# A change to a kernel

A Trainium2 kernel in raw Bass. Each change is traced through the code before it is run; then its result is given, and at the end why.

## The inputs

From the reference program:

~~~python
kernel_name = 'mk_decoder_preln_d1_seqx_r8_5c9738'
~~~

The reference program's inputs, by name, type and shape:

~~~text
x: float32 [4, 512, 128]
ctx_1024: float32 [4, 77, 128]
L0_attn_Wu: float32 [256, 128]
L0_attn_bu: float32 [256]
L0_attn_Wv: float32 [256, 128]
L0_attn_bv: float32 [256]
L0_attn_Wo: float32 [128, 256]
L0_attn_bo: float32 [128]
L0_attn_zero: float32 [8, 1]
L0_attn_pos: float32 [8, 255]
L0_xattn_Wq: float32 [128, 16, 64]
L0_xattn_Wk: float32 [128, 16, 64]
L0_xattn_Wv: float32 [128, 16, 64]
L0_xattn_Wo: float32 [16, 64, 128]
L0_xattn_proj: float32 [128, 64]
L0_ffn_router_w: float32 [8, 128]
L0_ffn_w_gate: float32 [8, 256, 128]
L0_ffn_w_up: float32 [8, 256, 128]
L0_ffn_w_down: float32 [8, 128, 256]
~~~

## The kernel

This version passes the check below. Parts that the changes do not touch are left out, as marked.

~~~python
import concourse.bass as bass
from concourse import mybir
from contextlib import ExitStack
F32 = mybir.dt.float32
F32R = mybir.dt.float32r
BF16 = mybir.dt.bfloat16
I32 = mybir.dt.int32
U32 = mybir.dt.uint32
ALU = mybir.AluOpType
ACT = mybir.ActivationFunctionType
AX = mybir.AxisListType
P = 128
NB = 4
POS = 512
TPB = POS // P
TILES = NB * TPB
D1 = 256
MH, MHD = 8, 32
CTX = 77
H, DH, M = 16, 64, 128
HA = P + 2
G = 4
NG = H // G
UNITS = H // 2
LAG = 3
E, HID = 8, 256
TOKENS = NB * POS
TOPK = 2
CAP = TOKENS
ROW = P + 2
PAD_ROW = E * CAP
BLOCKS = 40
RUN = TOPK * TOKENS // P + E - 1
RING = 8
XRING = 16
WRING = 8
AHEAD = 4
EARLY = 2 * RING
LATE = BLOCKS - EARLY
EBITS = 3
LN_EPS = 1e-5
RMS_EPS = 1e-8
RELU_EPS = 1e-3
RATIO = float(M) ** -0.5
NO_DEST = TOPK * TOKENS
def decoder_kernel(nc, x, ctxT, wuv, bu, bv, woaT, bo, coef, wk, wv, wq, wo, projT, router, wgu, wd,
                   out, xs, ys):
    with ExitStack() as ctx:
        def sb(name, shape, dt=F32, stack=ctx):
            return stack.enter_context(nc.sbuf_tensor(name, shape, dt))
        def sem(name):
            return ctx.enter_context(nc.semaphore(name))
        X = sb("X", [P, TILES, P])
# ... lines 54 to 60 left out
        kvw_sb = sb("kvw_sb", [P, NB, H * HA])
        router_sb = sb("router_sb", [P, E])
        y2 = sb("y2", [P, TPB, P])
        ident = sb("ident", [P, P])
        stats = sb("stats", [P, TILES, 6])
        moments = sb("moments", [P, TILES, 2])
        moments_b = sb("moments_b", [P, TPB, 2])
        rstd = sb("rstd", [P, TPB])
        l_diff = sb("l_diff", [P, TPB])
        var_eps = sb("var_eps", [P, TPB])
        p_mhalf = sb("p_mhalf", [P, TILES])
        iota_e = sb("iota_e", [P, E])
        tri = sb("tri", [P, E, E])
        before = sb("before", [P, P], BF16)
        ones_bf = sb("ones_bf", [P, P], BF16)
        dest = sb("dest", [P, NB, TOPK, TPB], I32)
        seq = sb("seq", [1, LATE])
        cap_e = sb("cap_e", [1, E])
        t_used = sb("t_used", [1, E + 1])
        pad_row = sb("pad_row", [P, ROW])
        base = sb("base", [P, E])
        table = sb("table", [1, BLOCKS], I32)
        word_of = sb("word_of", [1, BLOCKS // RING], I32)
        shifts = sb("shifts", [1, BLOCKS // RING, RING])
        with ExitStack() as first:
            def sa(name, shape, dt=F32):
                return sb(name, shape, dt, first)
            wuv_sb = sa("wuv_sb", [P, 2 * D1])
            projT_sb = sa("projT_sb", [P, 2 * M])
            wk_sb = sa("wk_sb", [P, H // 2, P])
            wv_sb = sa("wv_sb", [P, H // 2, P])
            wq_sb = sa("wq_sb", [P, H // 2, P])
            wo_sb = sa("wo_sb", [P, H // 2, 2 * P])
            warm = sa("warm", [P, POS], BF16)
            key_hi = sa("key_hi", [P, H * M], F32R)
            key_lo = sa("key_lo", [P, H * M], F32R)
            wvo_hi = sa("wvo_hi", [P, H * P], F32R)
            wvo_lo = sa("wvo_lo", [P, H * P], F32R)
            ctxT_sb = sa("ctxT_sb", [P, NB * CTX])
            ctxT_hi = sa("ctxT_hi", [P, NB * CTX], F32R)
            ctxT_lo = sa("ctxT_lo", [P, NB * CTX], F32R)
            kp = sa("kp", [CTX, 2, G * M])
            vw = sa("vw", [CTX, 2, G, HA])
            bias_v = sa("bias_v", [P, 2])
            bias_u = sa("bias_u", [P, 2])
            coef_sb = sa("coef_sb", [P, 2, NB])
            xn = sa("xn", [P, TPB, P])
            xnT = sa("xnT", [P, POS])
            v_hist = sa("v_hist", [P, NB, 2, POS])
            u_sb = sa("u_sb", [P, 2, POS])
            ln1 = sa("ln1", [P, 9, TILES])
            p_half = sa("p_half", [P, TILES])
            p_mone = sa("p_mone", [P, TILES])
        V_EPS, RSTD, STD, RMS, INV, SCALE, ONE_RSTD, NEG_SHIFT, SHIFT = range(9)
        wd_sb = sb("wd_sb", [P, E, HID])
        rows = sb("rows", [P, TOPK, TPB, ROW])
        y3T = sb("y3T", [P, POS])
        l_inv = sb("l_inv", [P, TPB])
        l_silu = sb("l_silu", [P, TPB])
        top_v = sb("top_v", [P, TPB, 8])
        top_i = sb("top_i", [P, TPB, 8], U32)
# ... lines 122 to 137 left out
        t_sum = sb("t_sum", [1, 2, LATE])
        t_tmp = sb("t_tmp", [1, E])
        wgu_sb = sb("wgu_sb", [P, WRING, 2 * HID])
        xb = sb("xb", [P, XRING, ROW])
        xT = sb("xT", [P, 2, P])
        silu_g = sb("silu_g", [P, 2, HID])
        hid = sb("hid", [P, 2, HID])
        yo = sb("yo", [P, XRING, P])
        with ExitStack() as second:
            def sc(name, shape, dt=F32):
                return sb(name, shape, dt, second)
            relu_z = sc("relu_z", [P, 2, POS])
            q = sc("q", [P, 4, POS])
            rden = sc("rden", [P, 2, TPB])
        y_back = sb("y_back", [P, NB, TOPK, POS])
        bank = [ctx.enter_context(nc.psum_tensor(f"bank{i}", [P, POS], F32)) for i in range(2)]
        num = ctx.enter_context(nc.psum_tensor("num", [P, TPB, POS], F32))
        bank += [num[:, i, :] for i in range(4)]
        bank += [ctx.enter_context(nc.psum_tensor(f"bank{i}", [P, POS], F32)) for i in (6, 7)]
        bank = [b if i in (2, 3, 4, 5) else b[:, :] for i, b in enumerate(bank)]
        uv_bank, kv_bank, ks_bank, o_bank, t_bank = bank[0:2], bank[2:4], bank[4:6], bank[6], bank[7]
        fold_bank = uv_bank + ks_bank
        z_bank = bank[0:2]
        ld_x = [sem(f"ld_x{n}") for n in range(NB)]
        ld_proj, ld_ctx, ld_wuv = map(sem, ("ld_proj", "ld_ctx", "ld_wuv"))
        ld_wk = [sem(f"ld_wk{g}") for g in range(NG)]
        ld_wvo = [sem(f"ld_wvo{i}") for i in range(2)]
        ld_wq = sem("ld_wq")
        warm_set, apart = sem("warm_set"), sem("apart")
        ld_bias, ld_small, ld_biaso, ld_woa, ld_wd = map(sem, ("ld_bias", "ld_small", "ld_biaso", "ld_woa", "ld_wd"))
        ld_wgu = [sem(f"ld_wgu{j}") for j in range(WRING)]
        filled = sem("filled")
        waits_passed = sem("waits_passed")
        consts = sem("consts")
        stats_done = sem("stats_done")
        moments_done = sem("moments_done")
        ln1_step = sem("ln1_step")
        ctx_hi_done, ctx_lo_done = sem("ctx_hi_done"), sem("ctx_lo_done")
        wk_full, wk_hi_done, wk_lo_done = sem("wk_full"), sem("wk_hi_done"), sem("wk_lo_done")
        wvo_full, wvo_hi_done, wvo_lo_done = sem("wvo_full"), sem("wvo_hi_done"), sem("wvo_lo_done")
        wq_full, wq_hi_done, wq_lo_done = sem("wq_full"), sem("wq_hi_done"), sem("wq_lo_done")
        xn_done, shortcut_done, biased = sem("xn_done"), sem("shortcut_done"), sem("biased")
        uv_full, uv_evac = sem("uv_full"), sem("uv_evac")
        kp_full, kp_done, vw_full, vw_done = sem("kp_full"), sem("kp_done"), sem("vw_full"), sem("vw_done")
        ks_full, ks_free = sem("ks_full"), sem("ks_free")
        t_full, t_free = sem("t_full"), sem("t_free")
        conv_step, o_prod = sem("conv_step"), sem("o_prod")
        o_full, o_free = sem("o_full"), sem("o_free")
        ln2_stats, ln2_moments, ln2_step, y2_done, y2T_hi_done = map(sem, ("ln2_stats", "ln2_moments", "ln2_step", "y2_done", "y2T_hi_done"))
        z_full, relu_done, q_done = map(sem, ("z_full", "relu_done", "q_done"))
        num_done, rden_done, att_done = sem("num_done"), sem("rden_done"), sem("att_done")
        tb_full = sem("tb_full")
        ln3_stats, ln3_moments, ln3_step, y3_done, y3T_done, y3_twice = map(
            sem, ("ln3_stats", "ln3_moments", "ln3_step", "y3_done", "y3T_done", "y3_twice"))
        logits_full, silu_w_done, rank_full = sem("logits_full"), sem("silu_w_done"), sem("rank_full")
        route = sem("route")
        dest_done, sent = sem("dest_done"), sem("sent")
# ... lines 195 to 204 left out
        def t_job(kind, n):
            order = [("xn", 0)]
            for m in range(1, NB):
                order += [("xn", m), ("y2", m - 1)]
            order += [("y2", NB - 1)]
            return order.index((kind, n))
        def split_matmul(ps, a_hi, a_lo, b_hi, b_lo, start=True, stop=True):
            nc.tensor.matmul(ps, a_hi, b_hi, start=start, stop=False)
            nc.tensor.matmul(ps, a_hi, b_lo, start=False, stop=False)
            return nc.tensor.matmul(ps, a_lo, b_hi, start=False, stop=stop)
        def batch(t, n):
            return t[:, n, :] if isinstance(n, int) else t[:, bass.ds(n, 1), :].rearrange("p a c -> p (a c)")
        def tile_of(n, t):
            return X[:, TPB * n + t, :] if isinstance(n, int) else \
                X[:, bass.ds(n * TPB + t, 1), :].rearrange("p a c -> p (a c)")
        xs_blocks = xs.rearrange("(a p) c -> p a c", p=P)
        x_view = x.rearrange("n (t p) d -> n p t d", p=P)
        out_view = out.rearrange("n (t p) d -> n p t d", p=P)
        ys_view = ys.rearrange("(n p a) d -> n p (a d)", n=NB, p=P)
        FILL_ROWS = xs_blocks.shape[1]
        CONSTS = 18 + RING
        WARM = 6
        PE_MIXER, PE_Y2, ACT_Y2, DVE_Y2, POOL_LN2 = 2, 6, 6, 3, 2
        POOL_NORM = 3
        SCATTER = (10, 11, 12, 13)
        DVE_NORM = 0
        DVE_ROUTE = (3, 3, 3, 3, 3, 4, 4, 4)
        DVE_TABLE = 5
        ACT_Y3 = 5
        ACT_SECOND = 8
        PE_Y3, PE_LOGITS, PE_RANKS = 5, 6, 8
        ROUTE_STEPS = 21
        TAKEN_STEP, DIFF_STEP = 11, 13
        NEVER_ZERO = -1e-30
        FILLS = 3 * 16
        ROWS_EARLY, WORDS_EARLY, USED, ROWS_LATE, WORDS_LATE = 11, 14, 19, 32, 35
        LN1_STEPS = 10
        gu_bank, tx_bank, dn_bank = bank[0:2], bank[2:4], bank[4:6]
        def wait_past(eng, semaphore, value):
            if not isinstance(value, int) or value > 0:
                eng.wait_ge(semaphore, value)
        def over_batches(eng, body, end):
            body(0, None)
            for n in range(1, NB):
                body(n, n - 1)
            end()
        def wait_alone(eng, semaphore, value):
            eng.wait_ge(semaphore, value)
            if not isinstance(value, int):
                eng.sem_inc(waits_passed, 1)
        def pipeline(eng, stages, window=None, beside=None, late=None, moved=()):
            depth = max(lag for lag, _ in stages)
            def tick(i, j):
                for lag, fn in stages:
                    s = i * RING + (j - lag)
                    if 0 <= s < RUN and (fn, s) not in moved:
                        fn(s, (j - lag) % RING, i + (j - lag) // RING, *((j - lag,) if window else ()))
            for i in range(BLOCKS // RING):
                if late and i == EARLY // RING:
                    late()
                if window:
                    window(i)
                for j in range(RING):
                    tick(i, j)
                    for step in (beside or {}).get(i * RING + j, ()):
                        step()
            if window:
                window(BLOCKS // RING)
            for j in range(depth):
                tick(BLOCKS // RING, j)
        @block.sync
        def _(sp):
            for g in range(NG):
                part = slice(G // 2 * g, G // 2 * (g + 1))
                sp.dma_start(wk_sb[:, part, :], wk[:, part, :]).then_inc(ld_wk[g], 16)
            for i in range(2):
                part = slice(G * i, G * (i + 1))
                sp.dma_start(wv_sb[:, part, :], wv[:, part, :]).then_inc(ld_wvo[i], 16)
                sp.dma_start(wo_sb[0:DH, part, 0:P], wo[0:DH, part, :]).then_inc(ld_wvo[i], 16)
                sp.dma_start(wo_sb[DH:P, part, P:2 * P], wo[DH:P, part, :]).then_inc(ld_wvo[i], 16)
            sp.dma_start(wuv_sb[:, :], wuv).then_inc(ld_wuv, 16)
            sp.dma_start(X[:, TPB:2 * TPB, :], x_view[1, :, :, :]).then_inc(ld_x[1], 16)
            for dst, src in ((bias_v[:, :], bv), (bias_u[:, :], bu)):
                sp.dma_start(dst, src).then_inc(ld_bias, 16)
            sp.dma_start(wq_sb[:, :, :], wq).then_inc(ld_wq, 16)
            for n in range(2, NB):
                sp.dma_start(X[:, TPB * n:TPB * (n + 1), :], x_view[n, :, :, :]).then_inc(ld_x[n], 16)
            for dst, src in ((coef_sb[:, :, :], coef), (router_sb[:, :], router)):
                sp.dma_start(dst, src).then_inc(ld_small, 16)
            sp.dma_start(bias_o[:, :], bo).then_inc(ld_biaso, 16)
            sp.dma_start(woa_sb[:, :, :], woaT).then_inc(ld_woa, 16)
            sp.wait_ge(consts, CONSTS)
            for a in range(0, FILL_ROWS, 43):
                sp.dma_start(xs_blocks[:, a:a + 43, :],
                             pad_row[:, :].unsqueeze(1).broadcast_to([P, 43, ROW])).then_inc(filled, 16)
            sp.wait_ge(wq_lo_done, NG)
            sp.wait_ge(o_full, NB)
            sp.wait_ge(ks_free, UNITS * NB)
            sp.dma_start(wd_sb[:, :, :], wd).then_inc(ld_wd, 16)
            rows_at = {}
            wgu_rows = wgu.rearrange("e p c -> (e p c)").rearrange("(r c) -> r c", r=E * CAP)
            def read_rows(first, last):
                for s in range(first, last):
                    rows_at[s] = sp.value_load(table[0:1, s:s + 1]).with_bounds(min_val=0, max_val=PAD_ROW)
            def load_rows(s):
                if s >= XRING:
                    sp.wait_ge(y_sent[s % XRING], s // XRING * 16)
                sp.dma_start(xb[:, s % XRING, :], xs[bass.ds(rows_at[s], P), :]).then_inc(ld_xb[s % XRING], 16)
            def load_weights(s):
                if s >= WRING:
                    sp.wait_ge(gu_full, s - WRING + 1)
                at = (rows_at[s] & ((E - 1) * CAP)).with_bounds(min_val=0, max_val=(E - 1) * CAP)
                sp.dma_start(wgu_sb[:, s % WRING, :], wgu_rows[bass.ds(at, CAP), :].rearrange("(p a) c -> p (a c)", p=P)
                             ).then_inc(ld_wgu[s % WRING], 16)
# ... lines 319 to 352 left out
        def _(pool):
            g = nc.gpsimd
            made = []
            def const(ins):
                ins.then_inc(consts, 1)
                made.append(ins)
# ... lines 359 to 367 left out
            const(g.iota(dest[:, :, :, :], [[POS * TOPK, NB], [TPB, TOPK], [1, TPB]], base=0, channel_multiplier=TOPK * TPB))
            const(g.iota(iota_e[:, :], [[1, E]], base=0, channel_multiplier=0, allow_small_or_imprecise_dtypes=True))
            pool.wait_ge(consts, 11)
            const(g.affine_select(out=ident[:, :], in_=ident[:, :], compare_op=ALU.not_equal, fill=1.0,
# ... lines 372 to 378 left out
            for j in range(RING):
                const(g.memset(shifts[:, :, j:j + 1], float(1 << EBITS * j)))
            const(g.iota(cap_e[:, :], [[CAP, E]], base=0, channel_multiplier=0, allow_small_or_imprecise_dtypes=True))
            const(g.memset(t_used[:, :], 0.0))
            assert len(made) == CONSTS
            g.iota(seq[:, :], [[1, LATE]], base=0, channel_multiplier=0,
                   allow_small_or_imprecise_dtypes=True).then_inc(ln1_step, 1)
            g.iota(base[:, :], [[CAP, E]], base=0, channel_multiplier=0,
                   allow_small_or_imprecise_dtypes=True).then_inc(ln1_step, 1)
            def ln1_chain(tiles, before):
                mean, var = moments[:, tiles, 0], moments[:, tiles, 1]
# ... lines 390 to 405 left out
            def scales(n):
                pool.wait_ge(moments_done, TPB * (n + 1))
                ln1_chain(slice(TPB * n, TPB * (n + 1)), LN1_STEPS * n + 2)
            scales(0)
            def ln_rstd(var_ap, step_sem, count):
                g.tensor_scalar(var_eps[:, :], var_ap, LN_EPS, None, ALU.add).then_inc(step_sem, 1)
                pool.wait_ge(step_sem, count + 1)
                g.tensor_tensor(rstd[:, :], var_eps[:, :], p_mhalf[:, 0:TPB], ALU.pow).then_inc(step_sem, 1)
            def ln2(n):
                pool.wait_ge(ln2_moments, TPB * (n + 1))
                ln_rstd(moments_b[:, :, 1], ln2_step, 2 * n)
# ... lines 417 to 436 left out
            def third_norm(m):
                wait_alone(pool, ln3_moments, m * TPB + TPB)
                g.tensor_scalar(var_eps[:, :], moments_b[:, :, 1], LN_EPS, None, ALU.add).then_inc(ln3_step, 1)
                if not isinstance(m, int) or m > 0:
                    wait_alone(pool, sent, m * 16 * TOPK * TPB)
                pool.wait_ge(ln3_step, m * 2 + 1)
                g.tensor_tensor(rstd[:, :], var_eps[:, :], p_mhalf[:, 0:TPB], ALU.pow).then_inc(ln3_step, 1)
                g.tensor_copy(rows[:, :, :, P].bitcast(I32),
                              batch4(dest, m).rearrange("p a k t -> p (a k) t")).then_inc(dest_done, 1)
            def batch4(t, m):
                return t[:, m:m + 1, :, :] if isinstance(m, int) else t[:, bass.ds(m, 1), :, :]
            def scatter(m, t):
                if t == 0:
                    pool.wait_ge(dest_done, m + 1)
                    pool.sem_inc(waits_passed, 1)
                    wait_alone(pool, y3_twice, m + 1)
                    wait_alone(pool, route, m * ROUTE_STEPS + ROUTE_STEPS + 1)
                for k in range(TOPK):
                    g.indirect_dma_start(
                        out=xs, out_offset=bass.IndirectOffsetOnAxis(ap=slot_i[:, t, k:k + 1], axis=0),
                        in_=rows[:, k, t, :], in_offset=None).then_inc(sent, 16)
            def attention(n, m):
                for k in range(H):
                    if m is None and k == POOL_LN2:
                        ln2(NB - 1)
                    if m is not None and k == POOL_NORM:
                        third_norm(m)
                    for t in range(TPB):
                        if m is not None and k == SCATTER[t]:
                            scatter(m, t)
            def last_routing():
                third_norm(NB - 1)
            over_batches(pool, attention, last_routing)
            def send(s, j, turn):
                wait_alone(pool, yo_done, s + 1)
                g.indirect_dma_start(
                    out=ys, out_offset=bass.IndirectOffsetOnAxis(ap=xb[:, s % XRING, P:P + 1].bitcast(I32), axis=0),
                    in_=yo[:, s % XRING, :], in_offset=None, bounds_check=NO_DEST - 1, oob_is_err=False).then_inc(y_sent[s % XRING], 16)
            pipeline(pool, [(2, send)], beside={5: [lambda t=t: scatter(NB - 1, t) for t in range(TPB)]})
        @block.scalar
        def _(act):
            a = nc.scalar
            act.dma_start(projT_sb[0:DH, 0:M], projT).then_inc(ld_proj, 16)
            act.dma_start(projT_sb[DH:P, M:2 * M], projT).then_inc(ld_proj, 16)
            act.dma_start(X[:, 0:TPB, :], x_view[0, :, :, :]).then_inc(ld_x[0], 16)
            act.dma_start(ctxT_sb[:, :], ctxT).then_inc(ld_ctx, 16)
            a.preload_act_table(ACT.Silu)
            def copy(dst, src, **kw):
                return a.activation(dst, src, ACT.Copy, **kw)
            for g in range(NG):
                act.wait_ge(wk_full, g + 1)
                copy(key_hi[:, POS * g:POS * (g + 1)], fold_bank[g], scale=RATIO).then_inc(wk_hi_done, 1)
            act.wait_ge(ld_ctx, 16)
            copy(ctxT_hi[:, :], ctxT_sb[:, :]).then_inc(ctx_hi_done, 1)
            for g in range(NG):
                act.wait_ge(wvo_full, g + 1)
                copy(wvo_hi[:, POS * g:POS * (g + 1)], fold_bank[g]).then_inc(wvo_hi_done, 1)
            act.wait_ge(consts, CONSTS)
            def y2T_high(n):
                act.wait_ge(t_full, t_job("y2", n) + 1)
                copy(y2T_hi[:, n, :], t_bank).then_inc(y2T_hi_done, 1)
            def wq_high(g):
                act.wait_ge(wq_full, g + 1)
                copy(feat_hi[:, POS * g:POS * (g + 1)], uv_bank[0], scale=RATIO).then_inc(wq_hi_done, 1)
            for n in range(NB):
                def values(i):
                    f = NG * n + i
                    act.wait_ge(vw_full, f + 1)
                    if f >= 2:
                        act.wait_ge(ks_full, 2 * (f - 1))
                    copy(vw[:, i % 2, :, 0:P], kv_bank[1][0:CTX, :].rearrange("p (h d) -> p h d", h=G)).then_inc(vw_done, 1)
                def keep_kvw(u):
                    act.wait_ge(ks_full, UNITS * n + u + 1)
                    copy(kvw_sb[:, n, 2 * HA * u:2 * HA * (u + 1)], ks_bank[u % 2][:, 0:2 * HA]).then_inc(ks_free, 1)
# ... lines 511 to 537 left out
            act.wait_ge(ks_free, UNITS * NB)
            act.wait_ge(wq_lo_done, NG)
            def turned_rows(m):
                act.wait_ge(tb_full, m + 1)
                copy(y3T[:, :], t_bank).then_inc(y3T_done, 1)
            def second_rows(m):
                act.wait_ge(y3_done, m * TPB + TPB)
                copy(rows[:, 1, :, 0:P], rows[:, 0, :, 0:P]).then_inc(y3_twice, 1)
            def second_silu(m):
                act.wait_ge(route, m * ROUTE_STEPS + DIFF_STEP + 1)
                a.activation(l_silu[:, :], l_diff[:, :], ACT.Silu).then_inc(silu_w_done, 1)
# ... lines 549 to 567 left out
            def keep_x(s, j, turn):
                act.wait_ge(tx_full, s + 1)
                copy(xT[:, j % 2, :], tx_bank[j % 2][:, 0:P]).then_inc(xT_done, 1)
            def gate(s, j, turn):
                act.wait_ge(gu_full, s + 1)
                a.activation(silu_g[:, j % 2, :], gu_bank[j % 2][:, 0:HID], ACT.Silu).then_inc(silu_done, 1)
            def weigh(s, j, turn):
                act.wait_ge(dn_full, s + 1)
                a.activation(yo[:, s % XRING, :], dn_bank[j % 2][:, 0:P], ACT.Copy,
                             scale=xb[:, s % XRING, P + 1:P + 2]).then_inc(yo_done, 1)
            pipeline(act, [(0, keep_x), (1, gate), (2, weigh)], beside={
                2: [lambda: turned_rows(NB - 1)],
                3: [lambda: second_rows(NB - 1)],
                4: [lambda: second_silu(NB - 1)]})
        @block.vector
        def _(dve):
            v = nc.vector
            def lo(dst, src, hi, scale=1.0, op=ALU.mult):
                return v.scalar_tensor_tensor(dst, src, scale, hi, op, ALU.subtract)
            def first_moments(n):
                dve.wait_ge(ld_x[n], 16)
                for t in range(TPB * n, TPB * (n + 1)):
                    v.bn_stats(stats[:, t, :], X[:, t, :]).then_inc(stats_done, 1)
                dve.wait_ge(stats_done, TPB * (n + 1))
                for t in range(TPB * n, TPB * (n + 1)):
                    v.bn_aggr(moments[:, t, :], stats[:, t, :]).then_inc(moments_done, 1)
            def wk_low(g):
                dve.wait_ge(wk_hi_done, g + 1)
                part = slice(POS * g, POS * (g + 1))
                lo(key_lo[:, part], fold_bank[g], key_hi[:, part], RATIO).then_inc(wk_lo_done, 1)
            def wvo_low(g):
                dve.wait_ge(wvo_hi_done, g + 1)
                part = slice(POS * g, POS * (g + 1))
                lo(wvo_lo[:, part], fold_bank[g], wvo_hi[:, part]).then_inc(wvo_lo_done, 1)
            v.memset(warm[:, :], 1.0).then_inc(warm_set, 1)
            v.memset(projT_sb[0:DH, M:2 * M], 0.0).then_inc(apart, 1)
            v.memset(projT_sb[DH:P, 0:M], 0.0).then_inc(apart, 1)
            v.memset(wo_sb[0:DH, :, P:2 * P], 0.0).then_inc(apart, 1)
            v.memset(wo_sb[DH:P, :, 0:P], 0.0).then_inc(apart, 1)
            first_moments(0)
            for g in range(NG):
                wk_low(g)
            dve.wait_ge(ctx_hi_done, 1)
            lo(ctxT_lo[:, :], ctxT_sb[:, :], ctxT_hi[:, :]).then_inc(ctx_lo_done, 1)
            wvo_low(0)
            wvo_low(1)
            def first_norm(n):
                dve.wait_ge(ln1_step, LN1_STEPS * (n + 1) + 2)
                if n:
                    dve.wait_ge(t_full, t_job("xn", n - 1) + 1)
                for t in range(TPB * n, TPB * (n + 1)):
                    v.tensor_scalar(xn[:, t % TPB, :], X[:, t, :], moments[:, t, 0:1], ln1[:, SCALE, t:t + 1],
                                    ALU.subtract, ALU.mult).then_inc(xn_done, 1)
            first_norm(0)
            steps = [0]
            def conv(ins):
                steps[0] += 1
                ins.then_inc(conv_step, 1)
            def residual(n):
                dve.wait_ge(o_full, n + 1)
                dve.wait_ge(biased, n + 1)
                part = X[:, TPB * n:TPB * (n + 1), :].rearrange("p t c -> p (t c)")
                v.tensor_tensor(part, part, o_bank, ALU.add).then_inc(o_free, 1)
                dve.wait_ge(o_free, n + 1)
                for t in range(TPB):
                    v.bn_stats(stats[:, t, :], X[:, TPB * n + t, :]).then_inc(ln2_stats, 1)
                dve.wait_ge(ln2_stats, TPB * (n + 1))
                for t in range(TPB):
                    v.bn_aggr(moments_b[:, t, :], stats[:, t, :]).then_inc(ln2_moments, 1)
            def second_norm(n):
                dve.wait_ge(ln2_step, 2 * (n + 1))
                for t in range(TPB):
                    v.tensor_scalar(y2[:, t, :], X[:, TPB * n + t, :], moments_b[:, t, 0:1], rstd[:, t:t + 1],
                                    ALU.subtract, ALU.mult).then_inc(y2_done, 1)
            def y2T_low(n):
                dve.wait_ge(y2T_hi_done, n + 1)
                lo(y2T_lo[:, n, :], t_bank, y2T_hi[:, n, :]).then_inc(t_free, 1)
            def wq_low(g):
                dve.wait_ge(wq_hi_done, g + 1)
                part = slice(POS * g, POS * (g + 1))
                lo(feat_lo[:, part], uv_bank[0], feat_hi[:, part], RATIO).then_inc(wq_lo_done, 1)
            def keys(n, i):
                f = NG * n + i
                dve.wait_ge(kp_full, f + 1)
                if f >= 2:
                    dve.wait_ge(ks_full, 2 * (f - 1))
                v.tensor_scalar(kp[:, i % 2, :], kv_bank[0][0:CTX, :], 0.0, RELU_EPS, ALU.max, ALU.add).then_inc(kp_done, 1)
# ... lines 655 to 658 left out
                def convolve(m):
                    for j in range(2):
                        if m == n:
                            conv(v.tensor_scalar(acc[:, n % 2, j, :], v_hist[:, 0, j, :], coef_sb[:, j, m:m + 1], None, ALU.mult))
                        else:
                            dve.wait_ge(conv_step, steps[0] - 1)
                            conv(v.scalar_tensor_tensor(acc[:, n % 2, j, :], v_hist[:, n - m, j, :], coef_sb[:, j, m:m + 1],
                                                        acc[:, n % 2, j, :], ALU.mult, ALU.add))
# ... lines 667 to 701 left out
            def over(ap, dim, shape):
                return ap.unsqueeze(dim).broadcast_to(shape)
            logits = o_bank[:, 0:TPB * E].rearrange("p (t e) -> p t e", e=E)
            rank = o_bank[:, 64:64 + TPB * E].rearrange("p (t e) -> p t e", e=E)
            total = o_bank[:, 128:128 + E]
            tcount = [0]
            def table_steps(first, count, start, stop):
                for make, wait in blocks_table(first, count)[start:stop]:
                    if wait and tcount[0]:
                        dve.wait_ge(table_step, tcount[0])
                    tcount[0] += 1
                    make().then_inc(table_step, 1)
            o = slice(0, 1)
            def blocks_table(first, count):
                steps = []
                def tstep(make, wait=True):
                    steps.append((make, wait))
                early = first == 0
# ... lines 720 to 743 left out
                assert len(steps) == (ROWS_EARLY if early else ROWS_LATE - USED)
                words = slice(first // RING, (first + count) // RING)
                tstep(lambda: v.scalar_tensor_tensor(t_sum[o, 0, 0:count], t_sum[o, 0, 0:count], float(E - 1),
                                                     shifts[o, 0:count // RING, :].rearrange("p a b -> p (a b)"),
# ... lines 748 to 752 left out
                if early:
# ... lines 754 to 758 left out
                    assert len(steps) == USED
                return steps
            def weighted_sum(n, h):
                f = n * H + h
# ... lines 763 to 770 left out
            def third_moments(m):
                wait_alone(dve, att_done, m * H * TPB + H * TPB)
                for t in range(TPB):
                    v.bn_stats(stats[:, t, :], tile_of(m, t)).then_inc(ln3_stats, 1)
                wait_alone(dve, ln3_stats, m * TPB + TPB)
                for t in range(TPB):
                    v.bn_aggr(moments_b[:, t, :], stats[:, t, :]).then_inc(ln3_moments, 1)
            def third_norm(m):
                dve.wait_ge(ln3_step, m * 2 + 2)
                for t in range(TPB):
                    v.tensor_scalar(rows[:, 0, t, 0:P], tile_of(m, t), moments_b[:, t, 0:1], rstd[:, t:t + 1],
                                    ALU.subtract, ALU.mult).then_inc(y3_done, 1)
            def routing(m):
                count = [0]
                def step(make, wait=True):
                    if wait:
                        wait_alone(dve, route, m * ROUTE_STEPS + count[0] + 1)
                    count[0] += 1
                    make().then_inc(route, 1)
                kk, ke, e3 = [P, TPB, TOPK], [P, TPB, TOPK, E], [P, TPB, E]
                def top():
                    dve.wait_ge(logits_full, m + 1)
                    for t in range(TPB):
                        step(lambda: v.max(top_v[:, t, :], logits[:, t, :]), False)
                def top_index():
                    for t in range(TPB):
                        step(lambda: v.max_index(top_i[:, t, :], top_v[:, t, :], logits[:, t, :]), t == 0)
                def choose():
                    step(lambda: v.tensor_copy(top_f[:, :, :], top_i[:, :, 0:TOPK]))
                    step(lambda: v.tensor_tensor(chosen[:, :, :, :], over(top_f[:, :, :], 3, ke),
                                                 iota_e[:, :].unsqueeze(1).unsqueeze(1).broadcast_to(ke), ALU.is_equal))
                def take():
                    step(lambda: v.tensor_tensor(taken[:, :, :], chosen[:, :, 0, :], chosen[:, :, 1, :], ALU.add))
                def difference():
                    step(lambda: v.tensor_tensor(l_diff[:, :], top_v[:, :, 1], top_v[:, :, 0], ALU.subtract), False)
                    step(lambda: v.tensor_scalar(l_diff[:, :], l_diff[:, :], NEVER_ZERO, None, ALU.min))
                def slots():
                    dve.wait_ge(rank_full, m + 1)
                    step(lambda: v.tensor_tensor(slot_e[:, :, :], rank, over(base[:, :], 1, e3), ALU.add), False)
                    step(lambda: v.tensor_tensor(slot_k[:, :, :, :], chosen[:, :, :, :], over(slot_e[:, :, :], 2, ke), ALU.mult))
                def places():
                    step(lambda: v.tensor_reduce(slot_f[:, :, :], slot_k[:, :, :, :], AX.X, ALU.add))
                    step(lambda: v.tensor_tensor(base[:, :], base[:, :], total, ALU.add), False)
                    step(lambda: v.tensor_copy(slot_i[:, :, :], slot_f[:, :, :]))
                def weights():
                    weight = rows[:, :, :, P + 1]
                    step(lambda: v.reciprocal(l_inv[:, :], l_diff[:, :]), False)
                    dve.wait_ge(silu_w_done, m + 1)
                    step(lambda: v.tensor_tensor(weight[:, 1, :], l_silu[:, :], l_inv[:, :], ALU.mult))
                    step(lambda: v.tensor_scalar(weight[:, 0, :], weight[:, 1, :], -1.0, 1.0, ALU.mult, ALU.add))
                    assert count[0] == ROUTE_STEPS, count[0]
                return [top, top_index, choose, take, difference, slots, places, weights]
            def attention(n, m):
                if m is not None:
                    third_moments(m)
                    steps = list(zip(DVE_ROUTE, routing(m), strict=True))
                for k in range(H):
                    if m is None and k == 0:
# ... lines 829 to 843 left out
            def last_routing():
                third_moments(NB - 1)
            over_batches(dve, attention, last_routing)
            def hidden(s, j, turn):
                dve.wait_ge(silu_done, s + 1)
                v.tensor_tensor(hid[:, j % 2, :], gu_bank[j % 2][:, HID:2 * HID], silu_g[:, j % 2, :], ALU.mult).then_inc(hid_done, 1)
            part = routing(NB - 1)
            pipeline(dve, [(1, hidden)], beside={
                1: [lambda: third_norm(NB - 1)],
                2: [lambda: table_steps(0, EARLY, WORDS_EARLY, USED)],
                3: part[0:5],
                4: part[5:8],
                5: [lambda: table_steps(EARLY, LATE, 0, 4)],
                6: [lambda: table_steps(EARLY, LATE, 4, 9)],
                7: [lambda: table_steps(EARLY, LATE, 9, 13)],
                8: [lambda: table_steps(EARLY, LATE, 13, 16)]})
            for n in range(NB):
                dve.wait_ge(ld_y[n], 16)
                part = X[:, TPB * n:TPB * (n + 1), :].rearrange("p t c -> p (t c)")
                for k in range(TOPK):
                    v.tensor_tensor(part, part, y_back[:, n, k, :], ALU.add).then_inc(add_step, 1)
                    if k == 0:
                        dve.wait_ge(add_step, 2 * n + 1)
        @block.tensor
        def _(pe):
            def transposes(dst, srcs):
                for i, src in enumerate(srcs):
                    last = nc.tensor.transpose(dst[:, P * i:P * (i + 1)], src, ident[:, :])
                return last
            pe.wait_ge(warm_set, 1)
            for i in range(WARM):
                nc.tensor.matmul(t_bank, warm[:, 0:P], warm[:, :], start=True, stop=True)
            def project(ps, w, g):
                for i in range(G // 2):
                    last = nc.tensor.matmul(ps[:, 2 * M * i:2 * M * (i + 1)], w[:, G // 2 * g + i, :], projT_sb[:, :],
                                            start=True, stop=True)
                return last
            pe.wait_ge(ld_proj, 32)
            pe.wait_ge(apart, 2)
            for g in range(NG):
                pe.wait_ge(ld_wk[g], 16)
                project(fold_bank[g], wk_sb, g).then_inc(wk_full, 1)
            pe.wait_ge(apart, 4)
            for g in range(NG):
                pe.wait_ge(ld_wvo[g // 2], 48)
                pe.wait_ge(wk_lo_done, g + 1)
                for i in range(G // 2):
                    last = nc.tensor.matmul(fold_bank[g][:, 2 * P * i:2 * P * (i + 1)], wv_sb[:, G // 2 * g + i, :],
                                            wo_sb[:, G // 2 * g + i, :], start=True, stop=True)
                last.then_inc(wvo_full, 1)
            def turn(kind, n):
                if t_job(kind, n):
                    pe.wait_ge(t_free, t_job(kind, n))
            def mixer_out(n):
                pe.wait_ge(o_prod, n + 1)
                if n == 0:
                    pe.wait_ge(ld_woa, 16)
                else:
                    pe.wait_ge(o_free, n)
                for t in range(TPB):
                    part = slice(P * t, P * (t + 1))
                    for j in range(2):
                        last = nc.tensor.matmul(o_bank[:, part], acc[:, n % 2, j, part], woa_sb[:, j, :],
                                                start=j == 0, stop=j == 1)
                last.then_inc(o_full, 1)
            def y2_back(n):
                pe.wait_ge(y2_done, TPB * (n + 1))
                turn("y2", n)
                transposes(t_bank, [y2[:, t, :] for t in range(TPB)]).then_inc(t_full, 1)
            for n in range(NB):
                c_hi, c_lo = (c[:, CTX * n:CTX * (n + 1)] for c in (ctxT_hi, ctxT_lo))
                def context(i):
                    f = NG * n + i
                    part = slice(POS * i, POS * (i + 1))
                    if n == 0:
                        pe.wait_ge(wk_lo_done, i + 1)
                    if f:
                        pe.wait_ge(kp_done, f)
# ... lines 922 to 927 left out
                def kvw(u):
                    job = UNITS * n + u
                    if job >= 2:
                        pe.wait_ge(ks_free, job - 1)
                    pe.wait_ge(kp_done, NG * n + u // 2 + 1)
                    pe.wait_ge(vw_done, NG * n + u // 2 + 1)
                    for i in range(2):
                        h = 2 * (u % 2) + i
                        last = nc.tensor.matmul(ks_bank[u % 2][:, HA * i:HA * (i + 1)], kp[:, (u // 2) % 2, M * h:M * (h + 1)],
                                                vw[:, (u // 2) % 2, h, :], start=True, stop=True)
                    last.then_inc(ks_full, 1)
                if n == 0:
                    pe.wait_ge(ctx_lo_done, 1)
# ... lines 941 to 950 left out
                for i in range(4):
                    if 4 * n + i >= 2:
                        pe.wait_ge(uv_evac, 4 * n + i - 1)
                    if n and i == 0:
                        pe.wait_ge(wq_lo_done, n)
                    w = slice(P * ((i + 2) % 4), P * ((i + 2) % 4 + 1))
                    nc.tensor.matmul(uv_bank[i % 2], wuv_sb[:, w], xnT[:, :], start=True, stop=True).then_inc(uv_full, 1)
                    if n and i == 0:
                        mixer_out(n - 1)
                if n == 0:
                    pe.wait_ge(wvo_lo_done, NG)
                kvw(0)
                kvw(1)
# ... lines 964 to 970 left out
                if n == 0:
                    pe.wait_ge(ld_wq, 16)
                project(uv_bank[0], wq_sb, n).then_inc(wq_full, 1)
                kvw(6)
                kvw(7)
                if n:
                    y2_back(n - 1)
            pe.wait_ge(wq_lo_done, NG)
            pe.wait_ge(ks_free, UNITS * NB)
            def features(n, h):
                wait_past(pe, relu_done, n * H + h - 1)
                part = slice(M * h, M * (h + 1))
                split_matmul(z_bank[h % 2], feat_hi[:, part], feat_lo[:, part], batch(y2T_hi, n), batch(y2T_lo, n)
                             ).then_inc(z_full, 1)
            def numerators(n, h):
                f = n * H + h
                pe.wait_ge(q_done, f + 1)
                kvw_h = batch(kvw_sb[:, :, HA * h:HA * (h + 1)], n)
                for t in range(TPB):
                    part = slice(P * t, P * (t + 1))
                    if t % 2 == 0:
                        wait_past(pe, att_done, (f - 2) * TPB + t + 2)
                    nc.tensor.matmul(num[:, 2 * (h % 2) + t // 2, HA * (t % 2):HA * (t % 2 + 1)], q[:, h % 4, part], kvw_h,
                                     start=True, stop=True).then_inc(num_done, 1)
            def turn_rows(m):
                pe.wait_ge(y3_done, m * TPB + TPB)
                transposes(t_bank, [rows[:, 0, t, 0:P] for t in range(TPB)]).then_inc(tb_full, 1)
            def router_logits(m):
                pe.wait_ge(y3T_done, m + 1)
                pe.wait_ge(route, m * ROUTE_STEPS + 1)
                for t in range(TPB):
                    last = nc.tensor.matmul(o_bank[:, E * t:E * (t + 1)], y3T[:, P * t:P * (t + 1)], router_sb[:, :],
                                            start=t == 0, stop=t == TPB - 1, skip_group_check=True)
                last.then_inc(logits_full, 1)
            def ranks(m):
                pe.wait_ge(route, m * ROUTE_STEPS + TAKEN_STEP + 1)
                nc.tensor.matmul(o_bank[:, 64:64 + TPB * E], before[:, :], taken[:, :, :].rearrange("p t e -> p (t e)"),
                                 start=True, stop=False, skip_group_check=True)
                for t in range(TPB):
                    if t + 1 < TPB:
                        nc.tensor.matmul(o_bank[:, 64 + E * (t + 1):64 + E * TPB].rearrange("p (a e) -> p a e", e=E), ones_bf[:, :],
                                         taken[:, t, :].unsqueeze(1).broadcast_to([P, TPB - 1 - t, E]),
                                         start=False, stop=False, skip_group_check=True)
                    last = nc.tensor.matmul(o_bank[:, 128:128 + E], ones_bf[:, :], taken[:, t, :],
                                            start=False, stop=t == TPB - 1, skip_group_check=True)
                last.then_inc(rank_full, 1)
            def attention(n, m):
                for k in range(H):
# ... lines 1019 to 1037 left out
            def last_routing():
                for h in range(H - LAG, H):
                    numerators(NB - 1, h)
# ... lines 1041 to 1044 left out
            def turn_x(s, j, turn, offset):
                pe.wait_ge(ld_xb[s % XRING], s // XRING * 16 + 16)
                wait_past(pe, xT_done, s - 1)
                nc.tensor.transpose(tx_bank[j % 2][:, 0:P], xb[:, s % XRING, 0:P], ident[:, :]).then_inc(tx_full, 1)
            def gate_up(s, j, turn, offset):
                pe.wait_ge(ld_wgu[s % WRING], s // WRING * 16 + 16)
                pe.wait_ge(xT_done, s + 1)
                wait_past(pe, hid_done, s - 1)
                for c in range(2 * HID // P):
                    part = slice(P * c, P * (c + 1))
                    last = nc.tensor.matmul(gu_bank[j % 2][:, part], wgu_sb[:, s % WRING, part], xT[:, j % 2, :],
                                            start=True, stop=True)
                last.then_inc(gu_full, 1)
            def down(s, j, turn, offset):
                e = expert(offset)
                pe.wait_ge(hid_done, s + 1)
                wait_past(pe, yo_done, s - 1)
                for c in range(2):
                    part = slice(P * c, P * (c + 1))
                    last = nc.tensor.matmul(dn_bank[j % 2][:, 0:P], hid[:, j % 2, part], one_expert(wd_sb[:, bass.ds(e, 1), part]),
                                            start=c == 0, stop=c == 1)
                last.then_inc(dn_full, 1)
            words = []
            def load_experts(i):
                words[:] = [pe.value_load(word_of[0:1, bass.ds(w, 1)]) if not isinstance(w, int) or 0 <= w < BLOCKS // RING
                            else None for w in (i - 1, i)]
            def expert(offset):
                word = words[0] if offset < 0 else words[1]
                return ((word >> (EBITS * (offset % RING))) & (E - 1)).with_bounds(min_val=0, max_val=E - 1)
            def one_expert(ap):
                return ap.rearrange("p a c -> p (a c)")
            pipeline(pe, [(0, turn_x), (1, gate_up), (2, down)], load_experts, beside={
                2: [lambda: turn_rows(NB - 1)],
                3: [lambda: router_logits(NB - 1)],
                4: [lambda: ranks(NB - 1)]},
                late=lambda: pe.wait_ge(table_step, WORDS_LATE))
def kernel(**inputs):
    import numpy as np
    import concourse.bacc as bacc
    from concourse.bass_utils import run_bass_kernel_spmd
    w = {k.replace("L0_", ""): np.asarray(v) for k, v in inputs.items()}
    coef = np.concatenate([w["attn_zero"], w["attn_pos"][:, :NB - 1]], axis=1)
    arrays = {
        "x": w["x"],
        "ctxT": w["ctx_1024"].transpose(2, 0, 1).reshape(P, NB * CTX),
        "wuv": np.concatenate([w["attn_Wu"].T, w["attn_Wv"].T], axis=1),
        "bu": w["attn_bu"].reshape(2, P).T,
        "bv": w["attn_bv"].reshape(2, P).T,
        "woaT": w["attn_Wo"].T.reshape(2, P, P).transpose(1, 0, 2),
        "bo": np.tile(w["attn_bo"].reshape(1, P), (P, 1)),
        "coef": np.repeat(coef, MHD, axis=0).reshape(2, P, NB).transpose(1, 0, 2),
        "wk": w["xattn_Wk"].transpose(1, 2, 0).reshape(H // 2, P, P).transpose(1, 0, 2),
        "wv": w["xattn_Wv"].transpose(1, 2, 0).reshape(H // 2, P, P).transpose(1, 0, 2),
        "wq": w["xattn_Wq"].transpose(1, 2, 0).reshape(H // 2, P, P).transpose(1, 0, 2),
        "wo": w["xattn_Wo"].reshape(H // 2, P, P).transpose(1, 0, 2),
        "projT": w["xattn_proj"].T,
        "router": w["ffn_router_w"].T,
        "wgu": np.concatenate([w["ffn_w_gate"].transpose(0, 2, 1), w["ffn_w_up"].transpose(0, 2, 1)], axis=2),
        "wd": w["ffn_w_down"].transpose(2, 0, 1).reshape(2, P, E, P).transpose(1, 2, 0, 3).reshape(P, E, HID),
    }
    nc = bacc.Bacc("TRN2", target_bir_lowering=False, num_devices=1)
    feed, args = {}, []
    for name, a in arrays.items():
        feed["in_" + name] = np.ascontiguousarray(a)
        args.append(nc.dram_tensor("in_" + name, a.shape, F32, kind="ExternalInput").ap())
    out = nc.dram_tensor("out", (NB, POS, P), F32, kind="ExternalOutput").ap()
    dispatched = nc.dram_tensor("dispatched", (PAD_ROW + P, ROW), F32, kind="Internal").ap()
    expert_out = nc.dram_tensor("expert_out", (TOPK * TOKENS, P), F32, kind="Internal").ap()
    decoder_kernel(nc, *args, out, dispatched, expert_out)
    r = run_bass_kernel_spmd(nc, [feed], core_ids=[0])
    return r.results[0]["out"]
~~~

## The check

Each version is built for the chip and then run in the instruction-level simulator with its race detector on. The run must end, and the outputs must be finite and agree with the reference within bounds. A version can fail by a data race, a semaphore race, a deadlock, NaN or inf, wrong values, a read of memory that it has not written, or a refusal by the build. The simulator fills memory that was never written with NaN and refuses most reads of bytes that still belong to an earlier tile.

## Change 1, to the kernel above

~~~diff
--- before.py
+++ after.py
@@ -86,11 +86,11 @@
             def sa(name, shape, dt=F32):
                 return sb(name, shape, dt, first)
             wuv_sb = sa("wuv_sb", [P, 2 * D1])
-            projT_sb = sa("projT_sb", [P, 2 * M])
+            projT_sb = sa("projT_sb", [P, M])
             wk_sb = sa("wk_sb", [P, H // 2, P])
             wv_sb = sa("wv_sb", [P, H // 2, P])
             wq_sb = sa("wq_sb", [P, H // 2, P])
-            wo_sb = sa("wo_sb", [P, H // 2, 2 * P])
+            wo_sb = sa("wo_sb", [P, H // 2, P])
             warm = sa("warm", [P, POS], BF16)
             key_hi = sa("key_hi", [P, H * M], F32R)
             key_lo = sa("key_lo", [P, H * M], F32R)
@@ -163,7 +163,7 @@
         ld_wk = [sem(f"ld_wk{g}") for g in range(NG)]
         ld_wvo = [sem(f"ld_wvo{i}") for i in range(2)]
         ld_wq = sem("ld_wq")
-        warm_set, apart = sem("warm_set"), sem("apart")
+        warm_set = sem("warm_set")
         ld_bias, ld_small, ld_biaso, ld_woa, ld_wd = map(sem, ("ld_bias", "ld_small", "ld_biaso", "ld_woa", "ld_wd"))
         ld_wgu = [sem(f"ld_wgu{j}") for j in range(WRING)]
         filled = sem("filled")
@@ -280,8 +280,7 @@
             for i in range(2):
                 part = slice(G * i, G * (i + 1))
                 sp.dma_start(wv_sb[:, part, :], wv[:, part, :]).then_inc(ld_wvo[i], 16)
-                sp.dma_start(wo_sb[0:DH, part, 0:P], wo[0:DH, part, :]).then_inc(ld_wvo[i], 16)
-                sp.dma_start(wo_sb[DH:P, part, P:2 * P], wo[DH:P, part, :]).then_inc(ld_wvo[i], 16)
+                sp.dma_start(wo_sb[:, part, :], wo[:, part, :]).then_inc(ld_wvo[i], 16)
             sp.dma_start(wuv_sb[:, :], wuv).then_inc(ld_wuv, 16)
             sp.dma_start(X[:, TPB:2 * TPB, :], x_view[1, :, :, :]).then_inc(ld_x[1], 16)
             for dst, src in ((bias_v[:, :], bv), (bias_u[:, :], bu)):
@@ -477,7 +476,7 @@
         def _(act):
             a = nc.scalar
             act.dma_start(projT_sb[0:DH, 0:M], projT).then_inc(ld_proj, 16)
-            act.dma_start(projT_sb[DH:P, M:2 * M], projT).then_inc(ld_proj, 16)
+            act.dma_start(projT_sb[DH:P, 0:M], projT).then_inc(ld_proj, 16)
             act.dma_start(X[:, 0:TPB, :], x_view[0, :, :, :]).then_inc(ld_x[0], 16)
             act.dma_start(ctxT_sb[:, :], ctxT).then_inc(ld_ctx, 16)
             a.preload_act_table(ACT.Silu)
@@ -600,10 +599,6 @@
                 part = slice(POS * g, POS * (g + 1))
                 lo(wvo_lo[:, part], fold_bank[g], wvo_hi[:, part]).then_inc(wvo_lo_done, 1)
             v.memset(warm[:, :], 1.0).then_inc(warm_set, 1)
-            v.memset(projT_sb[0:DH, M:2 * M], 0.0).then_inc(apart, 1)
-            v.memset(projT_sb[DH:P, 0:M], 0.0).then_inc(apart, 1)
-            v.memset(wo_sb[0:DH, :, P:2 * P], 0.0).then_inc(apart, 1)
-            v.memset(wo_sb[DH:P, :, 0:P], 0.0).then_inc(apart, 1)
             first_moments(0)
             for g in range(NG):
                 wk_low(g)
@@ -875,21 +870,24 @@
                 nc.tensor.matmul(t_bank, warm[:, 0:P], warm[:, :], start=True, stop=True)
             def project(ps, w, g):
                 for i in range(G // 2):
-                    last = nc.tensor.matmul(ps[:, 2 * M * i:2 * M * (i + 1)], w[:, G // 2 * g + i, :], projT_sb[:, :],
-                                            start=True, stop=True)
+                    for half in range(2):
+                        rows_of = slice(DH * half, DH * (half + 1))
+                        last = nc.tensor.matmul(ps[:, M * (2 * i + half):M * (2 * i + half + 1)], w[rows_of, G // 2 * g + i, :],
+                                                projT_sb[rows_of, 0:M], start=True, stop=True)
                 return last
             pe.wait_ge(ld_proj, 32)
-            pe.wait_ge(apart, 2)
             for g in range(NG):
                 pe.wait_ge(ld_wk[g], 16)
                 project(fold_bank[g], wk_sb, g).then_inc(wk_full, 1)
-            pe.wait_ge(apart, 4)
             for g in range(NG):
-                pe.wait_ge(ld_wvo[g // 2], 48)
+                pe.wait_ge(ld_wvo[g // 2], 32)
                 pe.wait_ge(wk_lo_done, g + 1)
                 for i in range(G // 2):
-                    last = nc.tensor.matmul(fold_bank[g][:, 2 * P * i:2 * P * (i + 1)], wv_sb[:, G // 2 * g + i, :],
-                                            wo_sb[:, G // 2 * g + i, :], start=True, stop=True)
+                    for half in range(2):
+                        rows_of = slice(DH * half, DH * (half + 1))
+                        last = nc.tensor.matmul(fold_bank[g][:, P * (2 * i + half):P * (2 * i + half + 1)],
+                                                wv_sb[rows_of, G // 2 * g + i, :], wo_sb[rows_of, G // 2 * g + i, :],
+                                                start=True, stop=True)
                 last.then_inc(wvo_full, 1)
             def turn(kind, n):
                 if t_job(kind, n):
~~~

### Trace

1. Hunks in order.
   - `projT_sb` shrinks from `[P, 2 * M]` to `[P, M]`, and `wo_sb` from `[P, H // 2, 2 * P]` to `[P, H // 2, P]`, both on the `first` stack.
   - Semaphore `apart` is dropped.
   - The two `wo_sb` loads per `i` become one, so `ld_wvo[i]` gets two increments of 16.
   - The second `projT` load lands at `[DH:P, 0:M]`.
   - Four DVE memsets go.
   - `project` and the wv·wo loop each split one K=128, N=256 matmul into two K=64, N=128 matmuls. They use partitions 0–63 and 64–127 and write `fold_bank[g]` or, for wq, `uv_bank[0]`.
   - The `apart` waits go, and the `ld_wvo` wait changes from 48 to 32.

2. Semaphore counts. `ld_wvo[0]` receives wv's 16 and wo's 16, total 32, and PE has `pe.wait_ge(ld_wvo[g // 2], 32)`, so both must be complete. `ld_proj` still receives 16 + 16 and is waited at 32. In the printed lines `apart` had increments only in the four memsets and waits at 2 and 4. All of these go together, so nothing waits for a missing increment.

3. Were the zeros needed by any remaining read? Formerly the zero blocks kept the two heads of a pair apart in a K=128 product. Now `projT_sb[rows_of, 0:M]` reads rows 0–63 or 64–127, columns 0–127, each filled by one of the two ACT loads. `wo_sb[rows_of, ...]` reads what `wo_sb[:, part, :]` loaded. The source `wo` is `[128, 8, 128]` and part is 0:4, then 4:8, so shapes agree. Every new read has a writer.

4. Arithmetic by hand, g = 0. For i = 0, half = 0 the output is columns 0:128, and for half = 1 columns 128:256. For i = 1 they are 256:384 and 384:512. Old output columns 0:128 were `w[0:64].T @ projT`, the other half having been multiplied by zero, so the new product is the same. At g = 3, i = 1 the weight index is 7, the last pair. The bank holds 512 fp32, exactly 2 KiB. Taken one after another, the values agree.

5. Operand legality. Stationary and moving operands are both `[64, 128]`, starting at partition 0 or 64 alike, and the output starts at partition 0 with 128 rows. The Trainium skill's TensorE page allows a row position taken from the operands' start at 0/32/64/96. The shapes are legal.

6. Aliasing. The `first` stack shortens by 512 + 4096 = 4608 bytes per partition, so later buffers overlay different early ones. From the printed shapes `wd_sb` occupies the first 8192 bytes: `wuv_sb` (2048), `projT_sb` (512), `wk_sb` (4096) and part of `wv_sb`. Is its DMA late enough? It waits for `wq_lo_done` at NG, `o_full` at NB and `ks_free` at `UNITS * NB`, and these follow all the PE reads of those weights.

7. Further along the stack `rows` and `y3T` fall on `wv_sb` and `wq_sb`, and the `second` buffers fall around `ctxT_*`, `kp`, `vw`, `xn`. The feature stage starts after `pe.wait_ge(wq_lo_done, NG)` and `pe.wait_ge(ks_free, UNITS * NB)`, so kp and vw are spent. The writers of `relu_z` and `q` and some small tensors are in left-out lines, so the exact map is not closed. No printed line shows a conflict there.

8. Are two neighbouring new matmuls ordered where they share PSUM? In `project(fold_bank[0], wk_sb, 0)` the PE issues half 0, using array rows 0–63, writing bank 0, partitions 0–127, columns 0:128. It then issues half 1, using array rows 64–127, writing the same bank 0 and the same four quadrants, columns 128:256. Nothing stands between them: the only increment is on `last`, after the fourth matmul, and no wait lies inside the loop.

9. Does in-order issue on one queue close this? The Trainium skill's TensorE page states that matmuls on distinct row groups run concurrently in the array, with starts about 4 ns apart, and that both starts and ends keep program order. Order of starts and ends does not prevent overlap: the streams of half 0 and half 1 write together.

10. Do different columns rescue it? The skill's PSUM page says different row tiles cannot access one PSUM bank at the same time, that software must synchronise them, and that two TensorE writes from different row tiles of one tiling mode into one bank × quadrant raise a collision, with error at 4 or more fp32 columns. Here each writes 128 columns. Column disjointness therefore does not help; the rule goes by bank and quadrant.

11. The pattern repeats. i = 1 of g = 0 follows with half 0 beside the previous half 1. The middle trip g = 2 writes `ks_bank[0]` likewise. The wv·wo loop repeats it for g = 0..3 after `wk_lo_done`, which orders PE against DVE but not the two halves. `project(uv_bank[0], wq_sb, n)` does so for n = 0..3. The old form used all 128 rows in every one of these matmuls, so no pair of row tiles existed there.

12. Accumulate bits. Every new matmul has `start=True`, clearing the whole bank's bits over all quadrants. Run one after another, that harms nothing already finished. With halves overlapping, it is a further way for the same pair to interfere, but not a separate fault in order.

13. Readers. ACT's `copy(key_hi..., fold_bank[g])` waits `wk_full`, attached to the last matmul, and DVE waits `wk_hi_done`. Cross-engine evacuation stays ordered, so the only unordered pair is PE against PE.

14. Weighing. Counts, initialisation, shapes and values close. The unsynchronised row-tile pair in one bank appears first in the wk fold, at g = 0, and recurs throughout. The forecast is a PSUM bank conflict, counted as a data race. The remaining doubt is whether the detector treats two same-queue TensorE writes to disjoint columns as conflicting; if not, the results would agree.

Verdict before the run: it fails with a data race (chance of passing: 27 in 100).

### Result

The version failed with a data race.

~~~text
PsumBankConflict: PSUM bank conflict (core 0): PE WRITE(bank0) and the earlier PE WRITE(bank0) both use PSUM bank 0, partitions 0-31, and nothing orders them: the earlier instruction is PE instruction #7 and engine PE is only synchronized with PE instructions through #0. PSUM collision: two Tensor Engine matmuls from different row tiles (stationary operands at SBUF partitions 0 and 64, tiling mode 64x128) write the same PSUM bank quadrant (partitions 0-127 and 0-127) without ordering. The PE array runs different row tiles of one tiling mode concurrently; on trn2 this is NRT error 1004 (PSUM_COLLISION) at 4 or more fp32 columns per matmul and silently wrong sums at 1-2 columns.
Prior Instruction I-3148 :  PE Matmult wait:S[ld_wk0]>=16 out=[dt.float32@bank0_set:[[512, 128], [1, 128]]] in=[dt.float32@projT_sb_set:[[128, 64], [1, 128]], dt.float32@wk_sb_set:[[1024, 64], [1, 128]]] start_tensor_calc=True stop_tensor_calc=True tile_size=(64, 128) tile_position=(0, 0) 
Current Instruction I-3149 :  PE Matmult out=[dt.float32@bank0_set+128:[[512, 128], [1, 128]]] in=[dt.float32@projT_sb_set+8192:[[128, 64], [1, 128]], dt.float32@wk_sb_set+65536:[[1024, 64], [1, 128]]] start_tensor_calc=True stop_tensor_calc=True tile_size=(64, 128) tile_position=(64, 0) 
~~~

## Trying a fix

Steps 8 to 11 found this fault. Instructions I-3148 and I-3149 are half 0 and half 1 of the wk fold at g = 0, i = 0, on bank 0. A completion wait must separate the halves in both loops; grouping by half leaves one switch per bank fill.

~~~diff
--- before.py
+++ after.py
@@ -164,5 +164,5 @@
         ld_wvo = [sem(f"ld_wvo{i}") for i in range(2)]
         ld_wq = sem("ld_wq")
-        warm_set = sem("warm_set")
+        warm_set, half_done = sem("warm_set"), sem("half_done")
         ld_bias, ld_small, ld_biaso, ld_woa, ld_wd = map(sem, ("ld_bias", "ld_small", "ld_biaso", "ld_woa", "ld_wd"))
         ld_wgu = [sem(f"ld_wgu{j}") for j in range(WRING)]
@@ -869,10 +869,17 @@
             for i in range(WARM):
                 nc.tensor.matmul(t_bank, warm[:, 0:P], warm[:, :], start=True, stop=True)
+            half_count = [0]
+            def finish_half(ins):
+                half_count[0] += 1
+                ins.then_inc(half_done, 1)
+                pe.wait_ge(half_done, half_count[0])
             def project(ps, w, g):
-                for i in range(G // 2):
-                    for half in range(2):
-                        rows_of = slice(DH * half, DH * (half + 1))
+                for half in range(2):
+                    rows_of = slice(DH * half, DH * (half + 1))
+                    for i in range(G // 2):
                         last = nc.tensor.matmul(ps[:, M * (2 * i + half):M * (2 * i + half + 1)], w[rows_of, G // 2 * g + i, :],
                                                 projT_sb[rows_of, 0:M], start=True, stop=True)
+                    if half == 0:
+                        finish_half(last)
                 return last
             pe.wait_ge(ld_proj, 32)
@@ -883,10 +890,12 @@
                 pe.wait_ge(ld_wvo[g // 2], 32)
                 pe.wait_ge(wk_lo_done, g + 1)
-                for i in range(G // 2):
-                    for half in range(2):
-                        rows_of = slice(DH * half, DH * (half + 1))
+                for half in range(2):
+                    rows_of = slice(DH * half, DH * (half + 1))
+                    for i in range(G // 2):
                         last = nc.tensor.matmul(fold_bank[g][:, P * (2 * i + half):P * (2 * i + half + 1)],
                                                 wv_sb[rows_of, G // 2 * g + i, :], wo_sb[rows_of, G // 2 * g + i, :],
                                                 start=True, stop=True)
+                    if half == 0:
+                        finish_half(last)
                 last.then_inc(wvo_full, 1)
             def turn(kind, n):
~~~

Each bank fill now runs two row-0 matmuls, waits for the second to complete, then runs the row-64 pair. Neighbouring g use different banks, and bank reuse already waits for evacuation. The new semaphore takes the place of apart and counts 4 + 4 + 4 = 12, each increment waited before the next. Columns and final increments are unchanged. The remaining risk is the 4608-byte shift of later buffers, whose writers are partly left out; a pass is likely. Chance of passing: 86 in 100.

The patched version passed the check.

The run confirms that the waits remove the conflict in the simulator; the patched version was not run on a chip. The patch cures the fault and keeps the smaller buffers and the dropped memsets. It gives up overlap between the two halves of one bank; in the wk and wv·wo folds, half 1 of a group may still overlap half 0 of the next, in another bank. The try's "Neighbouring g use different banks" does not hold for wq: every `project(uv_bank[0], wq_sb, n)` fills `uv_bank[0]`, and there `pe.wait_ge(wq_lo_done, n)` keeps one fill after the evacuation of the one before. The waits in the wv·wo and wq folds were not tested alone. For wq, "bank reuse already waits for evacuation" rests partly on left-out lines.

## Why change 1 failed

The deciding rule is on the Trainium skill's PSUM page: two TensorE writes from different row tiles of one tiling mode into one bank × quadrant need an order between them, disjoint columns or not. Before the change, the zero blocks let each fold matmul contract all 128 partitions, so these folds had no row tiles. By the same page a chip would be harmed too: such writes raise error 1004 at 4 or more fp32 columns, and each here writes 128. This kernel on a chip: not run.

The trace in hindsight. The forecast was right, and steps 8 to 10 decided it. One clause lacks ground: step 12 calls the clearing of the bits a further way for the pair to interfere, but every new matmul has `start=True` and overwrites its own columns, and the PSUM page finds four transposes with the same flag in one bank fine because nothing accumulates. Recounted: 512 + 4096 = 4608 bytes saved; `wd_sb` covers `wuv_sb` (2048), `projT_sb` (512), `wk_sb` (4096) and 1536 bytes of `wv_sb`; `ld_wvo[0]` and `ld_wvo[1]` each reach 32. Step 7 left the overlay map open because writers are left out, and its placing of the `second` buffers "around `ctxT_*`" rests on sizes that are partly left out; the shorter buffers stay in the patched version, so the simulator found no fault there. Step 14's doubt about the detector is settled by the message. The repeats in step 11 for wv·wo and wq follow from the same loop form, but no run showed them alone, since the check stopped at the first pair.

To carry over. When a full-height matmul is split into matmuls on different row tiles, such as partitions 0–63 and 64–127, check which PSUM bank and quadrants each part writes: two row tiles of one tiling mode whose outputs share a quadrant need different banks, or a wait or an explicit drain between them, even where their columns are disjoint.
